# A change to a kernel

A Trainium2 kernel in raw Bass for eight cores. Each change is traced through the code before it is run; then its result is given, and at the end why.

## The inputs

From the reference program:

~~~python
kernel_name = 'mk_recurrent_d1_jaxref_1024_0486b5'
def setup_inputs(seed: int = 0):
    np.random.seed(seed)
    _w = jnp.asarray
    def _L0_attn_setup():
        import jax, jax.numpy as jnp
        import numpy as np
        NUM_HEADS = 16
        USE_MASKING = True
        NEG_INF = -1000000000.0
        key = jax.random.key(seed)
        k1, k2 = jax.random.split(key)
        B, S, D = (2, 2048, 1024)
        x = jax.random.normal(k1, (B, S, D), dtype=jnp.float32)
        qkv_weights = jax.random.normal(k2, (D, 3 * D), dtype=jnp.float32) * (1.0 / np.sqrt(D))
        return {'x': x, 'qkv_weights': qkv_weights}
    _L0_attn_in = _L0_attn_setup()
    def _L0_ffn_setup():
        import jax, jax.numpy as jnp
        import numpy as np
        B, S, IN, OUT = (4, 8192, 1024, 1024)
        EPS = 1e-06
        def _xla_quantized_matmul(x2d, weight_q, weight_scale):
            amax = jnp.max(jnp.abs(x2d), axis=-1, keepdims=True)
            x_scale = jnp.maximum(amax, EPS) / 127.0
            x_q = jnp.clip(jnp.round(x2d / x_scale), -128, 127).astype(jnp.int8)
            acc = jax.lax.dot_general(x_q, weight_q, (((1,), (1,)), ((), ())), preferred_element_type=jnp.int32)
            return acc.astype(jnp.float32) * x_scale * weight_scale[None, :]
        key = jax.random.key(seed)
        k1, k2, k3, k4 = jax.random.split(key, 4)
        x = jax.random.normal(k1, (B, S, IN), dtype=jnp.float32)
        weight_q = jax.random.randint(k2, (OUT, IN), -128, 128, dtype=jnp.int32).astype(jnp.int8)
        weight_scale = jax.random.uniform(k3, (OUT,), dtype=jnp.float32, minval=0.001, maxval=0.01)
        bias = jax.random.normal(k4, (OUT,), dtype=jnp.float32) * 0.01
        return {'x': x, 'weight_q': weight_q, 'weight_scale': weight_scale, 'bias': bias}
    _L0_ffn_in = _L0_ffn_setup()
    _d = {
        "L0_attn_x": _L0_attn_in["x"],
        "L0_attn_qkv_weights": _L0_attn_in["qkv_weights"],
        "L0_ffn_weight_q": _L0_ffn_in["weight_q"],
        "L0_ffn_weight_scale": _L0_ffn_in["weight_scale"],
        "L0_ffn_bias": _L0_ffn_in["bias"],
    }
    _x0 = _d["L0_attn_x"]
    _d["L0_attn_x"] = jax.random.normal(jax.random.fold_in(jax.random.key(seed), 1), (4, 4096, 1024), dtype=_x0.dtype)
    del _x0
    return _d
~~~

## The kernel

This version passes the check below. Parts that the changes do not touch are left out, as marked.

~~~python
import numpy as np
import ml_dtypes
import concourse.bass as bass
import concourse.mybir as mybir
from contextlib import ExitStack
from concourse.bass_utils import run_bass_kernel_spmd
F32 = mybir.dt.float32
BF16 = mybir.dt.bfloat16
I8 = mybir.dt.int8
AF = mybir.ActivationFunctionType
ALU = mybir.AluOpType
AX = mybir.AxisListType
# ... lines 13 to 36 stand in the diff
        self.place = {}
# ... lines 38 to 54 stand in the diff
        return (n - 4) % self.NT
    def residuals(self):
        seq, self.added = [], []
        for e in self.seq:
            seq.append(e)
            if e == self.begun:
                seq.extend((("res", 0), ("res", 1)))
            if e[0] in ("gt", "out"):
                self.added.append(e)
                seq.append(("res", len(self.added) + 1))
        self.seq = [e for e in seq if e[0] != "res" or e[1] < len(self.added)]
# ... lines 66 to 73 stand in the diff
                add(("tr", i + 1))
            add(("kk", i))
            if i + 3 < NT:
                add(("norm", i + 3))
            if i + NX < NT:
                add(("load", i + NX))
            if i >= 1:
                add(("scat", i - 1))
            if i + 4 < NT:
                add(("stats", i + 4))
            for at, kind in ((6, "wv"), (11, "wq"), (16, "w8"), (20, "cst")):
                if i == at:
                    add((kind,))
        add(("scat", NT - 1))
    def fillers(self):
        NT, NC, NU = self.NT, self.NC, len(self.units)
        at = {x: n for n, x in enumerate(self.units)}
# ... lines 91 to 123 stand in the diff
                    continue
                later.remove(item)
                kind, n = item[1]
                if kind == "th":
                    seq.append(("th", n))
                    later.append((now["u"] + 2, ("gate", n)))
                elif kind == "pq":
                    seq.append(item[1])
                    later.append((now["u"] + 2, ("xtq", n)))
                elif kind == "xtq":
                    pass
                elif kind != "gate":
                    seq.append(item[1])
                elif n >= 4:
                    seq.append(("gt", n))
                else:
                    seq.append(("gm", n))
                    gated.add(n)
                    flush()
        def all_later(kinds):
            while any(it[1][0] in kinds for it in later):
                later_upto(min(it[0] for it in later if it[1][0] in kinds))
        def flush():
            while outs and len(gated) == 4:
                seq.append(("out", outs.pop(0)))
        def prepare(n):
            if n + 1 < NT:
                later.append((now["u"] + 1, ("pl", n + 1)))
            if n < NT:
                for ahead, kind in ((1, "pn"), (3, "pm"), (5, "pq")):
                    later.append((now["u"] + ahead, (kind, n)))
        def begin(g):
            groups.remove(g)
            e = g["e"]
            if e[0] == "xt":
# ... lines 159 to 174 stand in the diff
            return 2.0 if e[0] == "xt" else 1.0
        def pace(u):
            most = 0.0
            w = sum(weight(e) for e in open_group)
            r, v = 0.0, u
            for g in groups:
                while v < g["by"] and v < NU:
                    r += room[v]
                    v += 1
                w += g["w"]
                most = max(most, w / max(r, 0.5))
            return most
        def may(g, u):
            if g["e"][0] in ("xt", "f"):
                first = next(h for h in groups if h["e"][0] in ("xt", "f"))
                if first is not g or g["e"][0] == "xt" and any(
                        it[1][0] == "pq" or it[1][0] == "xtq" for it in later):
                    return False
            return g["after"] < u
        def demand(e):
            while e not in have:
                if open_group:
                    step()
# ... lines 198 to 237 stand in the diff
                    break
                credit -= weight(open_group[0])
                step()
        while groups or open_group:
            if not open_group:
                begin(groups[0])
            step()
        all_later(("th", "gate"))
        while pend:
            av(pend.pop(0))
def build_program(S=4096):
    NT = S // 128
    NC = S // TC
# ... lines 251 to 258 stand in the diff
    wq_h = nc.dram_tensor("wq", [D, DL], F32, kind="ExternalInput").ap()
    wk_h = nc.dram_tensor("wk", [D, DL], F32, kind="ExternalInput").ap()
    wv_h = nc.dram_tensor("wv", [D, DL], F32, kind="ExternalInput").ap()
    w8_h = nc.dram_tensor("w8", [D, DL], I8, kind="ExternalInput").ap()
    wsc_h = nc.dram_tensor("wsc", [DL], F32, kind="ExternalInput").ap()
    bia_h = nc.dram_tensor("bia", [DL], F32, kind="ExternalInput").ap()
    idb_h = nc.dram_tensor("idb", [128, 128], BF16, kind="ExternalInput").ap()
    out_h = nc.dram_tensor("out", [S, DL], F32, kind="ExternalOutput").ap()
    stack = ExitStack()
    def sb(name, shape, dt, st=stack):
        return st.enter_context(nc.sbuf_tensor(name, shape, dt))
    def ps(name, shape, dt):
# ... lines 271 to 277 stand in the diff
    Wq = sb("Wq", [128, 8, DL], BF16)
    w8s = sb("w8s", [128, 8, DL], BF16)
    idb = sb("idb_s", [128, 128], BF16)
    nhalf = sb("nhalf", [128, 1], F32)
    mv = sb("mv", [128, NT, 2], F32)
    bnst = sb("bnst", [128, 2, 12], F32)
# ... lines 284 to 299 stand in the diff
    wkst = [w[:].rearrange("p k f -> p (k f)").bitcast(F32).rearrange("p (k f) -> p k f", f=DL)
            for w in (Wq, w8s)]
    eT = [sb(f"eT{i}", [128, 1024], BF16) for i in range(NE)]
    x2 = [sb(f"x2_{i}", [128, D], F32) for i in range(2)]
# ... lines 304 to 319 stand in the diff
    s_cst, s_id, s_st = sem("const_in"), sem("ident_in"), sem("out_at")
# ... lines 321 to 326 stand in the diff
    s_xn = [sem("act_xn"), sem("pool_xnb")]
    s_tr, s_xT, s_k, s_sca = sem("pe_tr"), sem("act_xnT"), sem("pe_k"), sem("dve_scatter")
    s_pn, s_pmx, s_pq1, s_pq = sem("pool_xn"), sem("dve_max"), sem("dve_quant1"), sem("dve_quant")
# ... lines 330 to 346 stand in the diff
    def sync_program(s):
        for e in plan.seq:
            if e[0] == "wk":
                for j in range(4):
                    s.dma_start(out=staged(j), in_=wk_h[256 * j:256 * j + 256, :].rearrange(
                        "(kk p) f -> p kk f", p=128)).then_inc(s_wk[j], 16)
            elif e[0] == "load":
                i = e[1]
                if i >= NX:
                    s.wait_ge(s_xn[i % 2], (i - NX) // 2 + 1)
                s.dma_start(out=xst[i % NX][:], in_=x_h[128 * i:128 * i + 128, :]).then_inc(s_x[i % NX], 16)
            elif e[0] == "pl":
                n, i = e[1], plan.token(e[1])
                if n < 2:
                    s.wait_ge(s_k, NT)
                else:
                    s.wait_ge(s_pq, n - 1)
                s.dma_start(out=x2[n % 2][:], in_=x_h[128 * i:128 * i + 128, :]).then_inc(s_x2[n % 2], 16)
            elif e[0] == "res":
                m = e[1]
                src, n = plan.added[m]
                if m >= 2:
                    s.wait_ge(s_res, m - 1)
                if src == "gt":
                    i = plan.token(n)
# ... lines 372 to 384 stand in the diff
    def pool_program(g):
        g.memset(nhalf[:], -0.5).then_inc(s_half, 1)
        for e in plan.seq:
            if e[0] == "wv":
                g.dma_start(**weights(Wv, wv_h)).then_inc(s_wv, 16)
            elif e[0] == "cast":
                for j in (1, 3):
                    g.wait_ge(s_wk[j], 16)
                    g.tensor_copy(Wk[:, 2 * j:2 * j + 2, :], staged(j)).then_inc(s_wkc[1], 1)
            elif e[0] == "wq":
                for h in (0, 1):
                    g.wait_ge(s_wkc[h], 2)
                g.dma_start(**weights(Wq, wq_h)).then_inc(s_wq, 16)
            elif e[0] == "w8":
                g.dma_start(**weights(w8s, w8_h)).then_inc(s_w8, 16)
            elif e[0] == "stats":
# ... lines 401 to 403 left out
                g.tensor_scalar_add(vpe[:, b:b + 1], mv[:, i, 1:2], EPS_LN).then_inc(s_vpe, 1)
# ... lines 405 to 409 left out
                g.tensor_scalar(nmr[:, i:i + 1], mv[:, i, 0:1], rstd[:, i:i + 1], -1.0,
                                ALU.mult, ALU.mult).then_inc(s_nmr, 1)
            elif e[0] == "norm" and e[1] % 2 == 1:
                i = e[1]
                if i >= 3:
                    g.wait_ge(s_tr, i - 2)
                g.wait_ge(s_nmr, i + 1)
                g.tensor_scalar(xnb[i % 3][:], xst[i % NX][:], rstd[:, i:i + 1], nmr[:, i:i + 1],
                                ALU.mult, ALU.add).then_inc(s_xn[1], 1)
            elif e[0] == "pn":
                n, i = e[1], plan.token(e[1])
# ... lines 421 to 433 stand in the diff
            elif e[0] in ("gt", "out"):
                m = plan.added.index(e)
                if e[0] == "gt":
# ... lines 437 to 444 stand in the diff
                g.tensor_tensor(a, a, r, ALU.add).then_inc(s_res, 1)
    def vector_program(v):
        v.memset(v_aug[:, :, :, 64:65], 2.0).then_inc(s_ones, 1)
        for e in plan.seq:
            if e[0] == "stats":
                i = e[1]
                b = i % 2
                v.wait_ge(s_x[i % NX], 16 * (i // NX + 1))
                for h in (0, 1):
                    v.bn_stats(bnst[:, b, 6 * h:6 * h + 6],
                               xst[i % NX][:, 512 * h:512 * h + 512]).then_inc(s_bn, 1)
                v.wait_ge(s_bn, 2 * i + 2)
# ... lines 457 to 466 stand in the diff
                v.wait_ge(s_pn, n + 1)
                v.reduce_max(amx[:, col], x2[n % 2][:], AX.X, apply_absolute_value=True).then_inc(s_pmx, 1)
                v.wait_ge(s_pmx, 4 * n + 1)
                v.tensor_scalar_max(amx[:, col], amx[:, col], EPS_Q).then_inc(s_pmx, 1)
                v.wait_ge(s_pmx, 4 * n + 2)
                v.tensor_scalar_mul(xsc[:, col], amx[:, col], INV127)
                v.reciprocal(qinv[:, col], amx[:, col]).then_inc(s_pmx, 1)
                v.wait_ge(s_pmx, 4 * n + 3)
                v.tensor_scalar_mul(qinv[:, col], qinv[:, col], 127.0).then_inc(s_pmx, 1)
            elif e[0] == "pq":
                n = e[1]
                v.wait_ge(s_pmx, 4 * n + 4)
                v.tensor_scalar(x2[n % 2][:], x2[n % 2][:], qinv[:, n:n + 1], MAGIC,
                                ALU.mult, ALU.add).then_inc(s_pq1, 1)
                v.wait_ge(s_pq1, n + 1)
                if n >= 1:
                    v.wait_ge(s_bank, plan.bank("xt", n - 1) + 1)
                v.tensor_scalar_sub(xqb[:], x2[n % 2][:], MAGIC).then_inc(s_pq, 1)
# ... lines 485 to 509 stand in the diff
                c, j = i // 4, i % 4
# ... lines 511 to 517 stand in the diff
                v.wait_ge(s_th, n + 1)
                v.scalar_tensor_tensor(gB[:, n, :], th[:], 1.0, z1[:],
# ... lines 520 to 539 stand in the diff
        a.dma_start(out=idb[:], in_=idb_h).then_inc(s_id, 16)
        for e in plan.seq:
            if e[0] == "cast":
                for j in (0, 2):
                    a.wait_ge(s_wk[j], 16)
                    a.activation(Wk[:, 2 * j:2 * j + 2, :], staged(j), AF.Copy).then_inc(s_wkc[0], 1)
            elif e[0] == "cst":
                a.dma_start(out=wscB[:], in_=wsc_h.partition_broadcast(128)).then_inc(s_cst, 16)
                a.dma_start(out=biaB[:], in_=bia_h.partition_broadcast(128)).then_inc(s_cst, 16)
            elif e[0] == "norm" and e[1] % 2 == 0:
                i = e[1]
                if i >= 3:
                    a.wait_ge(s_tr, i - 2)
                a.wait_ge(s_nmr, i + 1)
                a.activation(xnb[i % 3][:], xst[i % NX][:], AF.Identity, bias=nmr[:, i:i + 1],
                             scale=rstd[:, i:i + 1]).then_inc(s_xn[0], 1)
            elif e[0] == "tr":
                i = e[1]
# ... lines 558 to 564 stand in the diff
                a.wait_ge(s_z, i + 1)
# ... lines 566 to 587 stand in the diff
                    t.wait_ge(s_xT, i - 1)
                t.wait_ge(s_xn[i % 2], i // 2 + 1)
                for k in range(8):
                    ins = t.transpose(pv[:, 128 * k:128 * k + 128],
                                      xnb[i % 3][:, 128 * k:128 * k + 128], idb[:])
                ins.then_inc(s_tr, 1)
            elif e[0] == "kk":
                i = e[1]
                c, j = i // 4, i % 4
                if i == 0:
                    for h in (0, 1):
                        t.wait_ge(s_wkc[h], 2)
                if i >= 4:
                    t.wait_ge(s_sca, i - 3)
                t.wait_ge(s_xT, i + 1)
                for m in (0, 1):
                    for k in range(8):
                        for h in (0, 1):
# ... lines 606 to 674 stand in the diff
                    t.wait_ge(s_exp, u + 1)
# ... lines 676 to 693 stand in the diff
    with nc.Block() as block:
        @block.sync
        def _(s):
            sync_program(s)
        @block.gpsimd
        def _(g):
            pool_program(g)
        @block.vector
# ... lines 702 to 712 left out
def _get_nc(S):
    if S not in _NC_CACHE:
        _NC_CACHE[S] = build_program(S)
    return _NC_CACHE[S]
def kernel(L0_attn_x, L0_attn_qkv_weights, L0_ffn_weight_q, L0_ffn_weight_scale,
           L0_ffn_bias):
    x = np.asarray(L0_attn_x)
    W = np.asarray(L0_attn_qkv_weights)
    w8 = np.asarray(L0_ffn_weight_q)
    wsc = np.asarray(L0_ffn_weight_scale)
    bia = np.asarray(L0_ffn_bias)
    B, S, D_ = x.shape
    assert D_ == D
    ident_b = np.eye(128, dtype=ml_dtypes.bfloat16)
    nc = _get_nc(S)
    in_maps = []
    for c in range(8):
        b, half = c // 2, c % 2
        hs = DL * half
        in_maps.append({
# ... lines 733 to 739 stand in the diff
            "bia": np.ascontiguousarray(bia[hs:hs + DL]),
            "idb": ident_b,
        })
    res = run_bass_kernel_spmd(nc, in_maps, core_ids=list(range(8)))
    out = np.empty((B, S, D), dtype=np.float32)
    for c in range(8):
        b, half = c // 2, c % 2
        out[b][:, DL * half:DL * half + DL] = np.asarray(res.results[c]["out"])
    return out
~~~

## The check

Each version is built for the chip and then run in the instruction-level simulator with its race detector on. The run must end, and the outputs must be finite and agree with the reference within bounds. A version can fail by a data race, a semaphore race, a deadlock, NaN or inf, wrong values, a read of memory that it has not written, or a refusal by the build. The simulator fills memory that was never written with NaN and refuses most reads of bytes that still belong to an earlier tile. The race detector takes semaphore waits and drains, with what follows from them, as order. Queue order serves between TensorE's matmuls and transposes, except in the row-tile case below; on another engine it does not order a compute instruction's write after an earlier compute instruction's read, whatever the distance. It also counts as data races, when nothing orders them, two engines on one PSUM bank and 32-partition quadrant, reads included; two matmuls from different row tiles of one tiling mode into one bank and quadrant; and two Pool instructions in which different Q7 cores both read or both write the same 16 partitions, the cores being counted from each operand's start partition. A wait on an engine's compute instruction covers its earlier compute instructions. Most reads of SBUF or PSUM bytes last written under another tensor's name are refused, padding included.

## Change 1, to the kernel above

~~~diff
--- before.py
+++ after.py
@@ -13,24 +13,26 @@
 D = 1024
 DL = 512
 NPAIR = 4
+NH = 8
 TC = 512
 EPS_LN = 1e-5
 EPS_Q = 1e-6
 INV127 = 1.0 / 127.0
 MAGIC = 12582912.0
-NE = 9
+NE = 6
+NQ = 5
 NX = 6
 FFN = (0, 0, 1, 3, 5, 7, 8, 8)
-LAG, HOLD = 3, 4
+LAG, HOLD = 3, 1
 class Plan:
     def __init__(self, NT, NC):
         self.NT, self.NC = NT, NC
         self.seq = []
-        self.units = [(c, P, jb) for c in range(NC) for P in range(NPAIR) for jb in range(4 * c + 4)]
-        self.group = {(c, P): n for n, (c, P) in enumerate((c, P) for c in range(NC) for P in range(NPAIR))}
+        self.units = [(c, h, w) for c in range(NC) for h in range(NH) for w in range(2 * c + 2)]
+        self.group = {(c, h): n for n, (c, h) in enumerate((c, h) for c in range(NC) for h in range(NH))}
         self.ends = {}
-        for u, (c, P, jb) in enumerate(self.units):
-            self.ends[c, P] = u
+        for u, (c, h, w) in enumerate(self.units):
+            self.ends[c, h] = u
         self.first_part()
         self.second_part()
         self.residuals()
@@ -38,17 +40,31 @@
         count = {}
         for e in self.seq:
             kind = e[0]
-            if kind in ("q", "f", "v") and e[-1] < 7:
+            if kind in ("q", "f", "v") and e[-2:] != (1, 7):
                 continue
-            key = e[:-1] if kind in ("q", "f", "v") else e
+            key = e[:-2] if kind in ("q", "f", "v") else e
             for name in (kind,) + (("bank",) if kind in ("q", "f", "v", "xt") else ()) + (
-                    ("gate",) if kind in ("gt", "gm", "out") else ()):
+                    ("gate",) if kind in ("gt", "gm", "out") else ()) + (
+                    ("nth",) if kind in ("q", "f", "v") else ()):
                 self.place[name, key] = count.get(name, 0)
                 count[name] = count.get(name, 0) + 1
+            if kind == "xt":
+                self.place["turned", key] = count.get("nth", 0) % 2
     def at(self, *key):
         return self.place[key[0], key]
     def bank(self, *key):
         return self.place["bank", key]
+    def pieces(self, u):
+        c, h, w = self.units[u]
+        if w < 2 * c:
+            return ((2 * w, 0, 0), (2 * w + 1, 0, 512))
+        if w == 2 * c:
+            return ((4 * c, 0, 0), (4 * c + 3, 384, 128))
+        return ((4 * c + 1, 128, 0), (4 * c + 2, 256, 256))
+    def nth(self, *key):
+        return self.place["nth", key]
+    def turned(self, n):
+        return self.place["turned", ("xt", n)]
     def gate(self, *key):
         return self.place["gate", key]
     def token(self, n):
@@ -66,8 +82,8 @@
     def first_part(self):
         NT, add = self.NT, self.seq.append
         for e in (("load", 0), ("load", 1), ("wk",), ("load", 2), ("load", 3), ("load", 4), ("load", 5),
-                  ("stats", 0), ("stats", 1), ("cast",), ("norm", 0), ("norm", 1), ("stats", 2),
-                  ("stats", 3), ("norm", 2), ("tr", 0)):
+                  ("stats", 0), ("norm", 0), ("cast",), ("stats", 1), ("norm", 1), ("tr", 0), ("stats", 2),
+                  ("stats", 3), ("norm", 2)):
             add(e)
         for i in range(NT):
             if i + 1 < NT:
@@ -91,33 +107,31 @@
         groups = []
         for c in range(NC):
             for f in range(NPAIR):
-                by = at[c, f, 0] - 2
-                if f:
-                    by = min(by, at[c, 0, 4 * c + 3])
-                groups.append({"e": ("q", c, f), "w": 8.0, "by": by, "after": self.ends[c - 1, f] if c else -1})
+                by = min(at[c, 2 * f, 0] - 5, at[c, 0, 2 * c + 1] if f else NU)
+                before = NPAIR * c + f - NQ
+                after = self.ends[before // NPAIR, 2 * (before % NPAIR) + 1] if before >= 0 else -1
+                groups.append({"e": ("q", c, f), "w": 16.0, "by": by, "after": after})
             for j in range(4):
-                groups.append({"e": ("v", 4 * c + j), "w": 8.0, "by": at[c, 0, 4 * c + j], "after": -1})
-        dues = [at[c, 0, 0] + 4 * (4 * c + 4) * (j + 1) // FFN[c] - 4 for c in range(NC) for j in range(FFN[c])]
+                by = at[c, 0, 2 * c + (j in (1, 2))]
+                groups.append({"e": ("v", 4 * c + j), "w": 16.0, "by": by, "after": -1})
+        dues = [at[c, 0, 0] + NH * (2 * c + 2) * (j + 1) // FFN[c] - 4 for c in range(NC) for j in range(FFN[c])]
         for n, by in enumerate(dues):
-            after = self.ends[self.token(n) // 4, NPAIR - 1] + LAG if n >= 4 else -1
+            after = self.ends[self.token(n) // 4, NH - 1] + LAG if n >= 4 else -1
             groups.append({"e": ("xt", n), "w": 2.0, "by": by - 6, "after": -1})
-            groups.append({"e": ("f", n), "w": 8.0, "by": by, "after": after})
+            groups.append({"e": ("f", n), "w": 16.0, "by": by, "after": after})
         groups.sort(key=lambda g: g["by"])
         return groups
     def second_part(self):
         NT, NC, units, seq = self.NT, self.NC, self.units, self.seq
         NU = len(units)
-        room = []
-        for c, P, jb in units:
-            jj = jb - 4 * c
-            room.append((1.0, 0.5, 0.0, 0.0)[jj] if jj > 0 else 1.0)
+        room = [1.0 if w < 2 * c else 0.6 for c, h, w in units]
         groups = self.fillers()
         have = set()
         open_group = []
         later = []
         gated = set()
         outs = []
-        now = {"u": -1, "ffn": -1}
+        now = {"u": -1, "end": -9}
         def later_upto(upto):
             for item in sorted(it for it in later if it[0] <= upto):
                 if item not in later:
@@ -159,16 +173,18 @@
                 all_later(("pl", "pn", "pm", "pq"))
                 open_group.append(e)
             else:
-                open_group.extend(e + (k,) for k in range(8))
+                open_group.extend(e + (half, k) for half in (0, 1) for k in range(8))
         def step():
             e = open_group.pop(0)
-            if e[0] == "f" and e[2] == 7:
+            if e[0] == "f" and e[2:] == (0, 7):
                 all_later(("th", "gate"))
             seq.append(e)
             if e[0] == "xt":
+                now["end"] = now["u"]
                 prepare(e[1] + 1)
-            elif e[-1] == 7:
-                have.add(e[:-1])
+            elif e[-2:] == (1, 7):
+                have.add(e[:-2])
+                now["end"] = now["u"]
                 if e[0] == "f":
                     later.append((now["u"] + 4, ("th", e[1])))
         def weight(e):
@@ -198,40 +214,38 @@
                 else:
                     begin(next(g for g in groups if g["e"] == e))
         def av(u):
-            c, P, jb = units[u]
-            if P == 0:
-                demand(("v", jb))
+            c, h, w = units[u]
+            if h == 0:
+                for jb, o, base in self.pieces(u):
+                    demand(("v", jb))
             seq.append(("av", u))
-            if jb == 4 * c + 3:
-                seq.append(("no", self.group[c, P]))
-                if c == NC - 1:
-                    outs.append(self.group[c, P])
+            if w == 2 * c + 1:
+                seq.append(("no", self.group[c, h]))
+                if c == NC - 1 and h % 2:
+                    outs.append(h // 2)
                     flush()
         seq.append(("pl", 0))
         self.begun = seq[-1]
         prepare(0)
         pend = []
         credit = 0.0
-        for u in range(0, NU, 2):
-            c, P, jb = units[u]
-            now["u"] = u + 1
-            demand(("q", c, P))
-            for v in (u, u + 1):
-                seq.append(("sc", v))
-                pend.append(v)
-            if not any(units[v][2] == 4 * units[v][0] + 3 for v in pend[:-2]):
-                later_upto(u + 1)
+        for u, (c, h, w) in enumerate(units):
+            now["u"] = u
+            demand(("q", c, h // 2))
+            seq.append(("sc", u))
+            pend.append(u)
+            if not any(units[v][2] == 2 * units[v][0] + 1 for v in pend[:-1]):
+                later_upto(u)
             while len(pend) > LAG and not (units[pend[0]][2] == 0 and len(pend) <= LAG + HOLD):
                 av(pend.pop(0))
-            credit += (room[u] + room[u + 1]) * pace(u)
+            credit += room[u] * pace(u)
             while credit > 0.0:
                 if not open_group:
+                    if now["end"] > u - 2:
+                        break
                     g = next((g for g in groups if may(g, u)), None)
                     if g is None:
                         credit = min(credit, 2.0)
-                        break
-                    if g["e"][0] == "f" and seq[-1] == ("xt", g["e"][1]):
-                        credit = min(credit, 4.0)
                         break
                     begin(g)
                 if credit < weight(open_group[0]):
@@ -251,8 +265,7 @@
     G = S // 64
     plan = Plan(NT, NC)
     units = plan.units
-    NG = len(plan.group)
-    chunk_pair = {n: cp for cp, n in plan.group.items()}
+    chunk_head = {n: ch for ch, n in plan.group.items()}
     nc = bass.Bass("TRN2", target_bir_lowering=False)
     x_h = nc.dram_tensor("x", [S, D], F32, kind="ExternalInput").ap()
     xr_h = nc.dram_tensor("xr", [S, DL], F32, kind="ExternalInput").ap()
@@ -271,7 +284,7 @@
         return stack.enter_context(nc.psum_tensor(name, shape, dt))
     def sem(name):
         return stack.enter_context(nc.semaphore(name))
-    kT = sb("kT", [128, NPAIR, S], BF16)
+    kT = sb("kT", [128, 4 * G, 64], BF16)
     v_aug = sb("v_aug", [128, NT, 8, 65], BF16)
     xnT = sb("xnT", [128, NC, 8, TC], BF16)
     Wv = sb("Wv", [128, 8, DL], BF16)
@@ -284,16 +297,14 @@
     vpe = sb("vpe", [128, 2], F32)
     rstd = sb("rstd", [128, NT], F32)
     nmr = sb("nmr", [128, NT], F32)
-    amx = sb("amx", [128, NT], F32)
-    qinv = sb("qinv", [128, NT], F32)
+    amx, qinv = mv[:, :, 0], mv[:, :, 1]
     xsc = sb("xsc", [128, NT], F32)
-    linv = sb("linv", [128, 2, 4], F32)
+    linv = [sb(f"linv{i}", [128, 4], F32) for i in range(2)]
     wscB = sb("wscB", [128, DL], F32)
     biaB = sb("biaB", [128, DL], F32)
-    qT = sb("qT", [128, NPAIR, TC], BF16)
+    qT = sb("qT", [128, 2, NQ, TC], BF16)
     first = ExitStack()
     Wk = sb("Wk", [128, 8, DL], BF16, first)
-    Wkv = Wk[:].rearrange("p k (q h d) -> p k q h d", q=NPAIR, h=2)
     xst = [sb(f"xst{i}", [128, D], F32, first) for i in range(NX)]
     xnb = [sb(f"xnb{i}", [128, D], BF16, first) for i in range(3)]
     first.close()
@@ -304,16 +315,16 @@
     xqb = sb("xqb", [128, D], BF16)
     xqT = [sb(f"xqT{i}", [128, 8, 128], BF16) for i in range(2)]
     gB = sb("gB", [128, 4, DL], BF16)
+    oS = [sb(f"oS{i}", [128, 4, 65], F32) for i in range(2)]
     z1 = sb("z1", [128, DL], F32)
     th = sb("th", [128, DL], F32)
     xres = [sb(f"xres{i}", [128, 512], F32) for i in range(2)]
     att = [xnT[:, c, :, :].rearrange("p k n -> p (k n)").bitcast(F32).rearrange(
         "p (t n) -> p t n", t=4) for c in range(NC)]
     sT = [ps(f"sT{i}", [128, 1024], F32) for i in range(2)]
-    O = ps("O", [128, 1024], F32)
-    pm = [ps(f"pm{i}", [128, 512], F32) for i in range(2)]
-    Ov = O[:].rearrange("p (h x) -> p h x", h=2)[:, :, 0:260].rearrange(
-        "p h (t e) -> p h t e", e=65)
+    O = ps("O", [128, 2, 512], F32)
+    pm = ps("pm", [128, 2, 512], F32)
+    pmb = pm[:].bitcast(BF16)
     s_wk = [sem(f"wk_in{j}") for j in range(4)]
     s_wv, s_wq, s_w8 = (sem(n) for n in ("wv_in", "wq_in", "w8_in"))
     s_wkc = [sem("act_wk"), sem("pool_wk")]
@@ -321,6 +332,7 @@
     s_x = [sem(f"x_in{i}") for i in range(NX)]
     s_x2 = [sem(f"x2_in{i}") for i in range(2)]
     s_xr = [sem(f"xr_in{i}") for i in range(2)]
+    s_qsw = [sem(f"q_swapped{i}") for i in range(NQ)]
     s_half, s_ones = sem("pool_nhalf"), sem("dve_ones")
     s_bn, s_agg = sem("dve_bnstats"), sem("dve_aggr")
     s_vpe, s_rst, s_nmr = sem("pool_vpe"), sem("pool_rstd"), sem("pool_nmr")
@@ -330,17 +342,17 @@
     s_bank, s_free = sem("pe_bank"), sem("dve_bank")
     s_z, s_th, s_gt1, s_gate = sem("pool_z"), sem("act_tanh"), sem("dve_gate1"), sem("dve_gate")
     s_sc, s_exp, s_msk, s_av = sem("pe_scores"), sem("act_exp"), sem("pool_mask"), sem("pe_av")
-    s_li, s_O, s_res = sem("dve_linv"), sem("dve_O"), sem("pool_out")
+    s_O, s_li, s_att, s_res = sem("dve_O"), sem("dve_linv"), sem("dve_att"), sem("pool_out")
+    s_half1 = sem("pe_half")
     def weights(dst, src):
         return dict(out=dst[:], in_=src.rearrange("(kk p) f -> p kk f", p=128))
     def rows(h, c, P):
         return h[TC * c:TC * c + TC, 128 * P:128 * P + 128].rearrange("(t p) d -> p t d", p=128)
-    def diagonal(u):
-        c, P, jb = units[u]
-        return jb - 4 * c
+    def qplace(c, f):
+        return (NPAIR * c + f) % NQ, (NPAIR * c + f) // NQ
     masked = {}
-    for u in range(len(units)):
-        if diagonal(u) >= 0:
+    for u, (c, h, w) in enumerate(units):
+        if w >= 2 * c:
             masked[u] = len(masked)
     def staged(j):
         return wkst[j // 2][:, 2 * (j % 2):2 * (j % 2) + 2, :]
@@ -372,13 +384,19 @@
                     s.dma_start(out=xres[m % 2][:], in_=xr_h[128 * i:128 * i + 128, :]).then_inc(s_xr[m % 2], 16)
                 else:
                     s.dma_start(out=xres[m % 2][:].rearrange("p (t d) -> p t d", t=4),
-                                in_=rows(xr_h, *chunk_pair[n])).then_inc(s_xr[m % 2], 16)
+                                in_=rows(xr_h, NC - 1, n)).then_inc(s_xr[m % 2], 16)
+            elif e[0] == "q" and e[-2:] == (1, 7):
+                c, f = e[1:3]
+                p, n = qplace(c, f)
+                s.wait_ge(s_free, plan.bank("q", c, f) + 1)
+                for r in (0, 64):
+                    s.dma_start(out=qT[64 - r:128 - r, 1, p, :], in_=qT[r:r + 64, 0, p, :]).then_inc(s_qsw[p], 16)
             elif e[0] == "gt":
                 i = plan.token(e[1])
                 s.wait_ge(s_res, plan.added.index(e) + 1)
                 s.dma_start(out=out_h[128 * i:128 * i + 128, :], in_=att[i // 4][:, i % 4, :]).then_inc(s_st, 16)
             elif e[0] == "out":
-                c, P = chunk_pair[e[1]]
+                c, P = NC - 1, e[1]
                 s.wait_ge(s_res, plan.added.index(e) + 1)
                 s.dma_start(out=rows(out_h, c, P), in_=att[c][:, :, 128 * P:128 * P + 128]).then_inc(s_st, 16)
         s.wait_ge(s_st, 16 * NT)
@@ -421,13 +439,15 @@
                 g.wait_ge(s_x2[n % 2], 16 * (n // 2 + 1))
                 g.tensor_scalar(x2[n % 2][:], x2[n % 2][:], rstd[:, i:i + 1], nmr[:, i:i + 1],
                                 ALU.mult, ALU.add).then_inc(s_pn, 1)
-            elif e[0] == "f" and e[2] == 7:
+            elif e[0] == "f" and e[2:] == (1, 7):
                 g.wait_ge(s_free, plan.bank("f", e[1]) + 1)
                 g.tensor_tensor(z1[:], z1[:], biaB[:], ALU.add).then_inc(s_z, 1)
             elif e[0] == "sc" and e[1] in masked:
                 u = e[1]
-                o = 128 * diagonal(u)
-                dg = eT[u % NE][:].rearrange("p (b n) -> p b n", b=2)[:, :, o:o + 128]
+                (jb, o, base), (jb2, o2, base2) = plan.pieces(u)
+                apart = base2 + o2 - base - o
+                dg = eT[u % NE][:, base + o:base + o + 2 * apart].rearrange(
+                    "p (b n) -> p b n", b=2)[:, :, 0:128]
                 g.wait_ge(s_exp, u + 1)
                 g.affine_select(dg, dg, [[0, 2], [1, 128]], ALU.is_ge, 0.0, base=0,
                                 channel_multiplier=-1).then_inc(s_msk, 1)
@@ -437,8 +457,7 @@
                     i = plan.token(e[1])
                     a, r = att[i // 4][:, i % 4, :], xres[m % 2][:]
                 else:
-                    c, P = chunk_pair[e[1]]
-                    a = att[c][:, :, 128 * P:128 * P + 128]
+                    a = att[NC - 1][:, :, 128 * e[1]:128 * e[1] + 128]
                     r = xres[m % 2][:].rearrange("p (t d) -> p t d", t=4)
                 g.wait_ge(s_xr[m % 2], 16 * (m // 2 + 1))
                 g.wait_ge(s_gate, plan.gate(*e) + 1)
@@ -457,10 +476,9 @@
                 v.bn_aggr(mv[:, i, :], bnst[:, b, :]).then_inc(s_agg, 1)
             elif e[0] == "scat":
                 i = e[1]
-                kd = kT[:, :, :].rearrange("p q (d m) -> p q d m", m=G)
                 v.wait_ge(s_k, i + 1)
-                v.tensor_copy(kd[:, :, :, 2 * i:2 * i + 2], kbank(i).rearrange(
-                    "p (m q d) -> p q d m", m=2, q=NPAIR)).then_inc(s_sca, 1)
+                v.tensor_copy(kT[:, :, 2 * i:2 * i + 2], kbank(i).rearrange(
+                    "p (m a) -> p a m", m=2)).then_inc(s_sca, 1)
             elif e[0] == "pm":
                 n = e[1]
                 col = slice(n, n + 1)
@@ -485,25 +503,28 @@
             elif e[0] == "xt":
                 n, b = e[1], plan.bank(*e)
                 v.wait_ge(s_bank, b + 1)
-                v.tensor_copy(xqT[n % 2][:], pm[b % 2][:].bitcast(BF16).rearrange(
-                    "p (k f) -> p k f", k=8)).then_inc(s_free, 1)
-            elif e[0] == "v" and e[2] == 7:
-                i, b = e[1], plan.bank(*e[:2])
+                v.tensor_copy(xqT[n % 2][:].rearrange("p k (r t) -> p r k t", r=2),
+                              pmb[:, ::-1 if plan.turned(n) else 1, 0:512].rearrange(
+                                  "p r (k t) -> p r k t", k=8)).then_inc(s_free, 1)
+            elif e[0] == "v" and e[-2:] == (1, 7):
+                i, b = e[1], plan.bank(*e[:-2])
                 v.wait_ge(s_bank, b + 1)
-                v.tensor_copy(v_aug[:, i, :, 0:64], pm[b % 2][:].rearrange(
-                    "p (h e) -> p h e", h=8)).then_inc(s_free, 1)
-            elif e[0] == "q" and e[3] == 7:
-                b = plan.bank(*e[:3])
+                v.tensor_copy(v_aug[:, i, :, 0:64].rearrange("p (g h) e -> p g h e", g=2),
+                              pm[:, :, 0:256].rearrange("p g (h e) -> p g h e", h=4)).then_inc(s_free, 1)
+            elif e[0] == "q" and e[-2:] == (1, 7):
+                c, f, b = e[1], e[2], plan.bank(*e[:-2])
                 v.wait_ge(s_bank, b + 1)
-                v.tensor_scalar_mul(qT[:, e[2], :], pm[b % 2][:], 0.125).then_inc(s_free, 1)
-            elif e[0] == "f" and e[2] == 7:
-                n, b = e[1], plan.bank(*e[:2])
+                v.tensor_copy(qT[:, 0, qplace(c, f)[0], :].rearrange("p (g n) -> p g n", g=2),
+                              pm[:, :, 0:256]).then_inc(s_free, 1)
+            elif e[0] == "f" and e[-2:] == (1, 7):
+                n, b = e[1], plan.bank(*e[:-2])
                 v.wait_ge(s_bank, b + 1)
                 if n == 0:
                     v.wait_ge(s_cst, 32)
                 else:
                     v.wait_ge(s_gate, plan.gate("gt" if n > 4 else "gm", n - 1) + 1)
-                v.scalar_tensor_tensor(z1[:], pm[b % 2][:], xsc[:, n:n + 1], wscB[:],
+                v.scalar_tensor_tensor(z1[:].rearrange("p (g n) -> p g n", g=2), pm[:, :, 0:256],
+                                       xsc[:, n:n + 1], wscB[:].rearrange("p (g n) -> p g n", g=2),
                                        ALU.mult, ALU.mult).then_inc(s_free, 1)
             elif e[0] == "gt":
                 n, i = e[1], plan.token(e[1])
@@ -511,7 +532,7 @@
                 v.wait_ge(s_th, n + 1)
                 v.scalar_tensor_tensor(th[:], th[:], 1.0, z1[:], ALU.add, ALU.mult).then_inc(s_gt1, 1)
                 v.wait_ge(s_gt1, n - 3)
-                v.wait_ge(s_O, NPAIR * c + NPAIR)
+                v.wait_ge(s_att, NH * c + NH)
                 v.tensor_tensor(att[c][:, j, :], att[c][:, j, :], th[:], ALU.mult).then_inc(s_gate, 1)
             elif e[0] == "gm":
                 n = e[1]
@@ -520,20 +541,23 @@
                                        ALU.add, ALU.mult).then_inc(s_gate, 1)
             elif e[0] == "no":
                 n = e[1]
-                c, P = chunk_pair[n]
-                v.wait_ge(s_av, plan.ends[c, P] + 1)
-                v.reciprocal(linv[:], Ov[:, :, :, 64]).then_inc(s_li, 1)
+                c, h = chunk_head[n]
+                v.wait_ge(s_av, plan.ends[c, h] + 1)
+                v.reduce_sum(oS[n % 2][:].rearrange("p t e -> p (t e)"),
+                             O[:, :, 0:260].rearrange("p r n -> p n r"), AX.X).then_inc(s_O, 1)
+                v.wait_ge(s_O, n + 1)
+                v.reciprocal(linv[n % 2][:], oS[n % 2][:, :, 64]).then_inc(s_li, 1)
                 v.wait_ge(s_li, n + 1)
-                if P == 0:
+                if h == 0:
                     v.wait_ge(s_bank, 1 + max([plan.bank("q", c, f) for f in range(NPAIR)]
                                               + [plan.bank("v", 4 * c + j) for j in range(4)]))
-                v.tensor_tensor(att[c][:, :, 128 * P:128 * P + 128].rearrange(
-                    "p t (h e) -> p h t e", h=2), Ov[:, :, :, 0:64],
-                    linv[:].unsqueeze(3).to_broadcast([128, 2, 4, 64]), ALU.mult).then_inc(s_O, 1)
+                v.tensor_tensor(att[c][:, :, 64 * h:64 * h + 64], oS[n % 2][:, :, 0:64],
+                                linv[n % 2][:].unsqueeze(2).to_broadcast([128, 4, 64]),
+                                ALU.mult).then_inc(s_att, 1)
             elif e[0] == "out":
-                c, P = chunk_pair[e[1]]
-                a = att[c][:, :, 128 * P:128 * P + 128]
-                v.wait_ge(s_O, e[1] + 1)
+                P = e[1]
+                a = att[NC - 1][:, :, 128 * P:128 * P + 128]
+                v.wait_ge(s_att, NH * (NC - 1) + 2 * P + 2)
                 v.wait_ge(s_gate, plan.gate("gm", 3) + 1)
                 v.tensor_tensor(a, a, gB[:, :, 128 * P:128 * P + 128], ALU.mult).then_inc(s_gate, 1)
     def scalar_program(a):
@@ -558,7 +582,7 @@
                 c, j = i // 4, i % 4
                 a.wait_ge(s_tr, i + 1)
                 a.activation(xnT[:, c, :, 128 * j:128 * j + 128],
-                             pm[i % 2][:].bitcast(BF16).rearrange("p (k f) -> p k f", k=8),
+                             pmb[:, i % 2, :].rearrange("p (k f) -> p k f", k=8),
                              AF.Copy).then_inc(s_xT, 1)
             elif e[0] == "th":
                 i = e[1]
@@ -566,22 +590,36 @@
                 a.activation(th[:], z1[:], AF.Tanh, scale=0.5).then_inc(s_th, 1)
             elif e[0] == "sc":
                 u = e[1]
-                o = 128 * max(0, diagonal(u))
+                (jb, o, base), (jb2, o2, base2) = plan.pieces(u)
+                used = slice(base + o, base2 + 512)
                 a.wait_ge(s_sc, u + 1)
-                a.activation(eT[u % NE][:].rearrange("p (b n) -> p b n", b=2)[:, :, o:512],
-                             sT[u % 2][:].rearrange("p (b n) -> p b n", b=2)[:, :, o:512],
-                             AF.Exp).then_inc(s_exp, 1)
+                a.activation(eT[u % NE][:, used], sT[u % 2][:, used], AF.Exp, scale=0.125).then_inc(s_exp, 1)
     def tensor_program(t):
         def bank_free(b):
-            if b >= 2:
-                t.wait_ge(s_free, b - 1)
+            if b >= 1:
+                t.wait_ge(s_free, b)
             else:
-                t.wait_ge(s_xT, NT - 1 + b)
+                t.wait_ge(s_xT, NT)
+        def group(e, left, right):
+            half, k = e[-2:]
+            b, n = plan.bank(*e[:-2]), plan.nth(*e[:-2])
+            if half == 1 and k == 0:
+                t.wait_ge(s_half1, 2 * n + 2)
+            for r in (0, 1):
+                g = r ^ half ^ n % 2
+                ins = t.matmul(pm[:, g, 0:256], left[64 * r:64 * r + 64],
+                               right[64 * r:64 * r + 64, 256 * g:256 * g + 256],
+                               start=(half == 0 and k == 0), stop=(half == 1 and k == 7),
+                               skip_group_check=True)
+                if half == 0 and k == 7:
+                    ins.then_inc(s_half1, 1)
+            if half == 1 and k == 7:
+                ins.then_inc(s_bank, 1)
         exps = 0
         for e in plan.seq:
             if e[0] == "tr":
                 i = e[1]
-                pv = pm[i % 2][:].bitcast(BF16)
+                pv = pmb[:, i % 2, :]
                 if i == 0:
                     t.wait_ge(s_id, 16)
                 if i >= 2:
@@ -606,69 +644,60 @@
                             ins = t.matmul(
                                 kbank(i)[64 * h:64 * h + 64, 256 * m:256 * m + 256],
                                 xnT[:, c, k, 128 * j + 64 * m:128 * j + 64 * m + 64],
-                                Wkv[:, k, :, h, :], start=(k == 0), stop=(k == 7))
+                                Wk[:, k, 256 * h:256 * h + 256], start=(k == 0), stop=(k == 7))
                 ins.then_inc(s_k, 1)
             elif e[0] == "xt":
-                i, b = e[1], plan.bank(*e)
-                pv = pm[b % 2][:].bitcast(BF16)
+                n, b = e[1], plan.bank(*e)
                 bank_free(b)
-                t.wait_ge(s_pq, i + 1)
+                t.wait_ge(s_pq, n + 1)
                 for k in range(8):
-                    ins = t.transpose(pv[:, 128 * k:128 * k + 128],
-                                      xqb[:, 128 * k:128 * k + 128], idb[:])
+                    for r in (0, 1):
+                        ins = t.transpose(pmb[:, r ^ plan.turned(n), 64 * k:64 * k + 64],
+                                          xqb[64 * r:64 * r + 64, 128 * k:128 * k + 128],
+                                          idb[64 * r:64 * r + 64, 64 * r:64 * r + 64])
                 ins.then_inc(s_bank, 1)
             elif e[0] == "v":
-                i, k = e[1:]
-                b = plan.bank("v", i)
-                if k == 0:
-                    bank_free(b)
+                i, half, k = e[1:]
+                if half == 0 and k == 0:
+                    bank_free(plan.bank("v", i))
                     if i == 0:
                         t.wait_ge(s_wv, 16)
-                ins = t.matmul(pm[b % 2][:], xnT[:, i // 4, k, 128 * (i % 4):128 * (i % 4) + 128],
-                               Wv[:, k, :], start=(k == 0), stop=(k == 7))
-                if k == 7:
-                    ins.then_inc(s_bank, 1)
+                group(e, xnT[:, i // 4, k, 128 * (i % 4):128 * (i % 4) + 128], Wv[:, k, :])
             elif e[0] == "q":
-                c, f, k = e[1:]
-                b = plan.bank("q", c, f)
-                if k == 0:
-                    bank_free(b)
+                c, f, half, k = e[1:]
+                if half == 0 and k == 0:
+                    bank_free(plan.bank("q", c, f))
                     if c == 0 and f == 0:
                         t.wait_ge(s_wq, 16)
-                ins = t.matmul(pm[b % 2][:], Wq[:, k, 128 * f:128 * f + 128], xnT[:, c, k, :],
-                               start=(k == 0), stop=(k == 7))
-                if k == 7:
-                    ins.then_inc(s_bank, 1)
+                group(e, Wq[:, k, 128 * f:128 * f + 128], xnT[:, c, k, :])
             elif e[0] == "f":
-                i, k = e[1:]
-                b = plan.bank("f", i)
-                if k == 0:
-                    if i == 0:
+                n, half, k = e[1:]
+                if half == 0 and k == 0:
+                    if n == 0:
                         t.wait_ge(s_w8, 16)
-                    t.wait_ge(s_free, max(b - 1, plan.bank("xt", i) + 1))
-                ins = t.matmul(pm[b % 2][:], xqT[i % 2][:, k, :], w8s[:, k, :],
-                               start=(k == 0), stop=(k == 7))
-                if k == 7:
-                    ins.then_inc(s_bank, 1)
+                    bank_free(plan.bank("f", n))
+                group(e, xqT[n % 2][:, k, :], w8s[:, k, :])
             elif e[0] == "sc":
                 u = e[1]
-                c, P, jb = units[u]
-                o = 128 * max(0, diagonal(u))
+                c, h, w = units[u]
+                p, n = qplace(c, h // 2)
                 if u == 0:
                     t.wait_ge(s_sca, NT)
                 if u >= 2 and u - 1 > exps:
                     t.wait_ge(s_exp, u - 1)
                     exps = u - 1
-                if jb == 0:
-                    t.wait_ge(s_free, plan.bank("q", c, P) + 1)
-                for h in (0, 1):
-                    ins = t.matmul(sT[u % 2][:, 512 * h + o:512 * h + 512],
-                                   kT[64 * h:64 * h + 64, P, 128 * jb:128 * jb + 128],
-                                   qT[64 * h:64 * h + 64, P, o:512], start=True, stop=True)
+                if w == 0 and h % 2 == 0:
+                    t.wait_ge(s_qsw[p], 32 * n + 32)
+                for jb, o, base in plan.pieces(u):
+                    r = jb % 2
+                    at = 32 * h + 2 * (jb // 2)
+                    ins = t.matmul(sT[u % 2][:, base + o:base + 512],
+                                   kT[64 * r:64 * r + 64, at:at + 2, :].rearrange("p a m -> p (a m)"),
+                                   qT[64 * r:64 * r + 64, int(r != h % 2), p, o:512], start=True, stop=True)
                 ins.then_inc(s_sc, 1)
             elif e[0] == "av":
                 u = e[1]
-                c, P, jb = units[u]
+                c, h, w = units[u]
                 if u in masked:
                     t.wait_ge(s_msk, masked[u] + 1)
                 elif u + 1 > exps:
@@ -676,18 +705,19 @@
                     exps = u + 1
                 if u == 0:
                     t.wait_ge(s_ones, 1)
-                elif jb == 0:
-                    t.wait_ge(s_O, plan.group[c, P])
-                if P == 0:
-                    t.wait_ge(s_free, plan.bank("v", jb) + 1)
-                for h in (0, 1):
-                    for it in range(max(0, diagonal(u)), 4):
-                        ins = t.matmul(
-                            O[:, 512 * h + 65 * it:512 * h + 65 * it + 65],
-                            eT[u % NE][:, 512 * h + 128 * it:512 * h + 128 * it + 128],
-                            v_aug[:, jb, 2 * P + h, :],
-                            start=(jb == 0 and it == 0), stop=(jb == 4 * c + it),
-                            skip_group_check=True)
+                elif w == 0:
+                    t.wait_ge(s_O, plan.group[c, h])
+                if h == 0:
+                    t.wait_ge(s_free, 1 + max(plan.bank("v", jb) for jb, o, base in plan.pieces(u)))
+                for jb, o, base in plan.pieces(u):
+                    for it in range(o // 128, 4):
+                        for r in (0, 1):
+                            ins = t.matmul(
+                                O[:, r, 65 * it:65 * it + 65],
+                                eT[u % NE][64 * r:64 * r + 64, base + 128 * it:base + 128 * it + 128],
+                                v_aug[64 * r:64 * r + 64, jb, h, :],
+                                start=(jb == 0 and it == 0), stop=(jb == 4 * c + min(it, 2)),
+                                skip_group_check=True)
                 ins.then_inc(s_av, 1)
     def kbank(i):
         return sT[i // 2 % 2][:, 512 * (i % 2):512 * (i % 2) + 512]
@@ -733,7 +763,8 @@
             "x": np.ascontiguousarray(x[b]),
             "xr": np.ascontiguousarray(x[b][:, hs:hs + DL]),
             "wq": np.ascontiguousarray(W[:, hs:hs + DL]),
-            "wk": np.ascontiguousarray(W[:, D + hs:D + hs + DL]),
+            "wk": np.ascontiguousarray(W[:, D + hs:D + hs + DL].reshape(D, NH, 16, 2, 2).transpose(
+                0, 3, 1, 2, 4).reshape(D, DL)),
             "wv": np.ascontiguousarray(W[:, 2 * D + hs:2 * D + hs + DL]),
             "w8": np.ascontiguousarray(w8[hs:hs + DL, :].T),
             "wsc": np.ascontiguousarray(wsc[hs:hs + DL]),
~~~

### Trace

1. The diff, hunk by hunk.
- Constants: NH=8, NQ=5, `NE` 9→6, `HOLD` 4→1.
- `Plan`: units become (chunk c, head h, w), two key blocks each; `pieces`, `nth` and `turned` added; groups have 16 steps with `(half, k)`.
- `first_part`: norm 0 moves ahead of the weight cast.
- `fillers`: new due times, `after` from a five-slot qT.
- `second_part`: one unit per trip, and a new gate `if now["end"] > u - 2: break`.
- Buffers: kT [128, 256, 64], qT [128, 2, 5, 512], oS, two linv, `amx`/`qinv` inside mv, O and pm as two banks each.
- Semaphores: s_qsw[5], s_half1, s_att added.
- Sync: half-swap DMAs of qT. Pool: mask over `apart`. Vector: evacuations from both pm banks, reduce_sum over the O banks. Scalar: Exp with scale 0.125. PE: 64-row matmuls throughout. Host: wk columns permuted.

2. K layout. The host sends head-dim d = 4a+2r+e to column 256r+32h+2a+e. `Wk[:, k, 256 * h:256 * h + 256]` gives each r its own partition half. Block jb holds d = 2jb and 2jb+1, so r = jb%2 and `at = 32 * h + 2 * (jb // 2)`. The scatter writes kT[:, a, 2i:2i+2]. These agree.

3. Do two row tiles share a PSUM bank in the scores? For w<2c, r=0 goes to columns 0–511 and r=1 to 512–1023. For w=2c, 4c (r=0) fills bank 0 and 4c+3 (r=1) fills 512–639. For w=2c+1, 4c+1 (r=1) fills 128–511 and 4c+2 (r=0) fills 512–767. The banks are distinct; unit u+2 waits for Exp of u. Closed.

4. The Exp slices are 0–1023, 0–639 and 128–767, exactly the written columns. The mask with `apart` 512 touches 0–127 and 512–639; with 384 it touches 128–255 and 512–639. Both are the diagonal blocks.

5. `group` uses `g = r ^ half ^ n % 2`: in one half the two row tiles have different banks, and the swap waits `s_half1 >= 2 * n + 2`, which is two increments per group. `bank_free(b)` then demands every earlier evacuation. The av matmuls put row r in bank r of O. No row-tile conflict.

6. eT reuse: after the loop at most four units are pending, so av of u-5 precedes sc of u on the PE; `s_sc` therefore covers av of u-6. For oS[n%2], the reduce of n waits s_av, whose first av waited `s_O >= n`, the reduce of n-1, which comes after the multiply of n-2. Both close.

7. The new spacing gate and the order of the first filler groups need a hand run. Due times for chunk 0: q(0,1) -1, v0 and v3 0, then q(0,2), q(0,3), v1 and v2 1. All have `after` -1. Pace at u=0 is about 112/0.6, so credit is ample.
- u=0: `demand(("q", 0, 0))` emits q(0,0); end=0. sc0. The gate 0 > -2 breaks.
- u=1: sc1; 0 > -1 breaks.
- u=2: sc2; 0 > 0 is false, so q(0,1) runs; end=2; then 2 > 0 breaks.
- u=3: sc3; four pending, unit 0 has w=0, so `len(pend) <= LAG + HOLD` holds it back. 2 > 1 breaks.
- u=4: sc4; five pending, so av0 demands v0 and v3; then av1 demands v1 and v2; then ("no", 0). end=4; the gate breaks.
- u=5: sc5; break.
- u=6: sc6, av2, av3, no 1; 4 > 4 is false, so q(0,2) runs; end=6.
- u=7: sc7; unit 4 held; break.
- u=8: sc8, av4, av5, no 2, and only then q(0,3).

8. Bank numbers follow: q(0,0)=0, q(0,1)=1, v0=2, v3=3, v1=4, v2=5, q(0,2)=6, q(0,3)=7. For head 0 the Vector program runs reduce_sum (s_O=1) and reciprocal, then
`v.wait_ge(s_bank, 1 + max([plan.bank("q", c, f) for f in range(NPAIR)]`
which is `s_bank >= 8`: q(0,3) must be complete.

9. Can the PE reach q(0,3) while Vector sits there? The six evacuations before it are done, so s_free=6. av2 waits `s_O >= 1`, which is met before the blocked wait. q(0,2) needs `bank_free(6)`, s_free >= 6: met, and s_bank becomes 7. sc7 needs only Exp, on ScalarE.

sc8 is unit (0,4,0), with w=0 and h even, so it executes `t.wait_ge(s_qsw[p], 32 * n + 32)` with p=2, n=0: 32. The increments come from Sync's two swap DMAs, which first do `s.wait_ge(s_free, plan.bank("q", c, f) + 1)`, s_free >= 7. The seventh increment is Vector's evacuation of q(0,2), which stands after no 0 and no 1 in `plan.seq`. The Trainium skill states that VectorE's queue is strict FIFO, so it cannot pass the blocked multiply.

10. Is there another way out of the cycle? PE is in front of q(0,3), Vector needs q(0,3), Sync needs Vector, PE needs Sync. MATMULs start in program order by the Trainium skill, so the PE cannot skip sc8. Were sc8 to pass, av4 would still wait `s_O >= 2`, the reduce of head 1, also behind the blocked wait. No other instruction increments s_bank: only `group`'s last matmul and `xt` do, and the first `xt` is due around unit 86. The cycle is closed.

11. Could the hand run be wrong on which group is picked? The sort is stable and q(0,2) is appended before q(0,3); even with them exchanged, only one group fits at u=6, and `demand` at u=8 would place the other in front of sc8 with `bank_free(7)`, which needs an evacuation Vector cannot reach. Either order locks. With `credit` large and `open_group` empty after 16 steps, the gate is the only control. Its two-unit spacing defeats the due of 1 set by `at[c, 0, 2 * c + 1] if f else NU`, which nothing enforces by `demand`.

12. Remaining places. `amx` over mv: Vector writes it only after s_pn, and the Pool's mv reads are earlier. qT slot reuse: the evacuation waits s_bank of a projection begun after the old heads' last scores. The SBUF changes include shrinking kinds (three fewer eT) beside a wider qT; the full sum is left open here.

13. Weighing: no race or illegal operand was found on the path up to unit 8. The circular wait there depends only on the plan, not on timing, so it is met on every schedule. The forecast is that the run stops in chunk 0, with Vector at s_bank >= 8 and the PE at the swapped q of pair 2.

Verdict before the run: it deadlocks (chance of passing: 4 in 100).

### Result

The version deadlocked.

~~~text
DeadlockException: Deadlock detected!
simulate(): machine quiescent with 5 timeline(s) still parked — deadlock:
  Core 0: PE waits for SP, SP waits for DVE, DVE waits for PE.
  Core 0: PE is stuck at I-5697 (EventSemaphore, just before kernel.py:694): q_swapped2 (Sem124) is 0 and must be >= 32. SP I-121 (DMACopy, kernel.py:393) would add 16, but comes 1 instruction after I-120, where SP is stuck; 11 more instructions would add to it.
  Core 0: SP is stuck at I-120 (EventSemaphore, just before kernel.py:393): dve_bank (Sem145) is 6 and must be >= 7. DVE I-1380 (TensorCopy, kernel.py:517) would add 1, but comes 9 instructions after I-1371, where DVE is stuck; 121 more instructions would add to it.
  Core 0: DVE is stuck at I-1371 (EventSemaphore, just before kernel.py:554): pe_bank (Sem144) is 7 and must be >= 8. PE I-5756 (Matmult, kernel.py:610) would add 1, but comes 59 instructions after I-5697, where PE is stuck; 120 more instructions would add to it.
  Core 0: PL is stuck at I-665 (EventSemaphore, just before kernel.py:452): act_exp (Sem151) is 8 and must be >= 9. ACT I-2777 (Activation, kernel.py:596) would add 1, but comes 1 instruction after I-2776, where ACT is stuck; 567 more instructions would add to it.
  Core 0: ACT is stuck at I-2776 (EventSemaphore, just before kernel.py:596): pe_scores (Sem150) is 8 and must be >= 9. PE I-5699 (Matmult, kernel.py:694) would add 1, but comes 2 instructions after I-5697, where PE is stuck; 567 more instructions would add to it.
~~~

## Trying a fix

Steps 7 to 10 found this cycle: DVE's dve `pe_bank` 7 of 8 is the wait of head 0's `no`, SP's `dve_bank` 6 of 7 its swap for q(0,2), PE's `q_swapped2` 0 of 32 sc8. PL and ACT follow behind. The plan must place q(0,3) before `("no", 0)`.

~~~diff
--- before.py
+++ after.py
@@ -221,4 +221,7 @@
             seq.append(("av", u))
             if w == 2 * c + 1:
+                if h == 0:
+                    for f in range(NPAIR):
+                        demand(("q", c, f))
                 seq.append(("no", self.group[c, h]))
                 if c == NC - 1 and h % 2:
~~~

In every chunk the four q projections and their evacuations now precede the first `no`, so its bank wait names earlier plan entries only, and `xnT` stays protected. A demanded q(c,f) reuses a `qT` slot whose old scores belong to chunk c-1 or earlier, all issued by then. No space is added. The risk is a fault past unit 8 that the deadlock hid, such as the reversed bank view in `xt` or a row-tile race. Chance of passing: 80 in 100.

The patched version passed the check.

The run confirms that demanding the four queries before each chunk's first `no` removes the circular wait, and that nothing it hid fails the check; the patched version was not run on a chip. The patch cures the fault. It adds no wait, but `demand` passes over the two-unit spacing, so part of that spacing is given up in chunk 0. Exempting due query groups from the gate in `second_part` would be another place; it was not tried, and since credit also decides when a group begins, it alone would not guarantee the order.

## Why change 1 failed

The rule is that whatever a blocking wait names must stand, on the engine that supplies it, before any instruction that needs the waiting engine's later work, directly or through a third engine. It comes from the code: under `if h == 0:` the wait protects the `xnT` chunk, which `att` overlays, yet `av` demands only the value projections. The earlier kernel had the same wait. Without the gate, its first-trip credit placed all of chunk 0's queries before any `no`.

A chip would hang too (not run): each engine waits in its own program, and the Trainium skill lists unsatisfiable semaphore waits as a hang.

The trace in hindsight. The forecast was right. Steps 7 to 9 decided it, and their counts are those in the message. Step 10's unit 86 for the first `xt` also recounts: 48 + 48 - 4 - 6. One line of step 1 is false, though nothing in the verdict rests on it: the matmuls are not 64-row throughout, since `tr` and `kk` still take all 128 rows of `xnb`, `xnT` and `Wk`. The SBUF sum that step 12 left open is settled as far as the build goes, since the failing version was built and simulated. The simulator pass of the patched version found no race in the paths closed by steps 3 to 6 and 12, but settles nothing about the chip.

To carry over. When a change spaces out or delays filler groups in a static plan, check for every chunk, and by hand at least for the first, that every group an in-order engine waits for is emitted before any instruction of the group's own engine that depends, directly or through other engines, on the waiting engine's later work.
